# A change to a kernel

A Trainium2 kernel in Tile for eight cores. Each change is traced through the code before it is run; then its result is given, and at the end why.

## The inputs

From the reference program:

~~~python
kernel_name = 'mk_adj_ffn_d1_adj_r2_20ecc3'
~~~

The reference program's inputs, by name, type and shape, before any split over the cores:

~~~text
x: bfloat16 [128, 128, 128]
adj: bfloat16 [128, 128, 128]
L0_gnn_e_weight: bfloat16 [128, 128]
L0_gnn_Wx: bfloat16 [128, 128]
L0_gnn_Wh: bfloat16 [128, 128]
L0_gnn_b: bfloat16 [128]
L0_ffn_gate_w: bfloat16 [128, 16]
L0_ffn_gate_b: bfloat16 [16]
L0_ffn_w1: bfloat16 [16, 128, 256]
L0_ffn_b1: bfloat16 [16, 256]
L0_ffn_w2: bfloat16 [16, 256, 128]
L0_ffn_b2: bfloat16 [16, 128]
L0_ffn_gamma: bfloat16 [128]
L0_ffn_beta: bfloat16 [128]
~~~

## The kernel

This version passes the check below.

~~~python
import contextlib
from concourse import mybir, masks
import concourse.bass as bass
BF = mybir.dt.bfloat16
F32 = mybir.dt.float32
ALU = mybir.AluOpType
ACTF = mybir.ActivationFunctionType
ENG = mybir.EngineType
NB = 16
L = 128
D = 128
NE = 16
S = 8
NCH = L // S
SP_ = 32
NA = 10
NXP = 6
def input_shard_spec():
    cores = ("core_a", "core_b", "hbm")
    return {"x": (cores, None, None), "adj": (cores, None, None)}
def kernel(tc, ins, outs):
    nc = tc.nc
    x, adj = ins["x"], ins["adj"]
    out = outs[0]
    st = contextlib.ExitStack()
    with st:
        cst = st.enter_context(tc.tile_pool(name="cst", bufs=1))
        wk = st.enter_context(tc.tile_pool(name="wk", bufs=3))
        big = st.enter_context(tc.tile_pool(name="big", bufs=3))
        hp = st.enter_context(tc.tile_pool(name="hp", bufs=5))
        dr = st.enter_context(tc.tile_pool(name="dr", bufs=3, space=bass.MemoryType.DRAM))
        ppx = st.enter_context(tc.tile_pool(name="ppx", bufs=2, space=bass.MemoryType.PSUM))
        ppz = st.enter_context(tc.tile_pool(name="ppz", bufs=3, space=bass.MemoryType.PSUM))
        ppo = st.enter_context(tc.tile_pool(name="ppo", bufs=1, space=bass.MemoryType.PSUM))
        ppt = st.enter_context(tc.tile_pool(name="ppt", bufs=2, space=bass.MemoryType.PSUM))
        x_l = cst.tile([128, NB, D], BF, name="x_l")
        g_l = cst.tile([128, NB, L], BF, name="g_l")
        ew = cst.tile([128, 128], BF, name="ew")
        wx = cst.tile([128, 128], BF, name="wx")
        wh = cst.tile([128, 128], BF, name="wh")
        bvec = cst.tile([128, 1], BF, name="bvec")
        gw = cst.tile([128, NE], BF, name="gw")
        b2 = cst.tile([128, D], BF, name="b2")
        gam = cst.tile([128, D], BF, name="gam")
        bet = cst.tile([128, D], BF, name="bet")
        gbt = cst.tile([128, NE], BF, name="gbt")
        w1 = cst.tile([128, NE, 256], BF, name="w1")
        x_t = cst.tile([128, NCH, D], BF, name="x_t")
        w2 = cst.tile([128, NE, 2, D], BF, name="w2")
        for q in range(4):
            bs = slice(q * 4, q * 4 + 4)
            nc.sync.dma_start(out=x_l[:, bs, :], in_=x[bs].rearrange("b l d -> l b d"))
            nc.sync.dma_start(out=g_l[:, bs, :], in_=adj[bs].rearrange("b l d -> l b d"))
        nc.scalar.dma_start(out=ew[:], in_=ins["L0_gnn_e_weight"][:, :])
        nc.scalar.dma_start(out=wx[:], in_=ins["L0_gnn_Wx"][:, :])
        warm = cst.tile([128, 1], F32, name="warm")
        nc.vector.memset(warm[:], 0.0)
        nc.scalar.activation(warm[:], warm[:], ACTF.Tanh)
        nc.sync.dma_start(out=wh[:], in_=ins["L0_gnn_Wh"][:, :])
        nc.sync.dma_start(out=bvec[:], in_=ins["L0_gnn_b"][:].rearrange("(p o) -> p o", o=1))
        half = cst.tile([128, 4], F32, name="half")
        nc.gpsimd.memset(half[:], 0.5)
        nhalf = cst.tile([128, 1], F32, name="nhalf")
        nc.gpsimd.memset(nhalf[:], -0.5)
        idf = cst.tile([128, 128], F32, name="idf")
        masks.make_identity(nc, idf[:])
        cmat = cst.tile([128, 128], BF, name="cmat")
        nc.vector.tensor_scalar(cmat[:], idf[:], 1.0 / 128, None, ALU.subtract)
        h0 = cst.tile([128, NB], BF, name="h0")
        nc.vector.memset(h0[:], 0.0)
        ones = cst.tile([128, 512], BF, name="ones")
        nc.vector.memset(ones[:], 1.0)
        def rsq(o, v):
            nc.gpsimd.tensor_scalar(o, v, 1e-5, None, ALU.add)
            nc.gpsimd.tensor_tensor(o, o, nhalf[:], ALU.pow)
        W = cst.tile([128, 128], BF, name="W")
        xT = cst.tile([128, NCH, 128], BF, name="xT")
        P_sb = cst.tile([128, L, NB], BF, name="P_sb")
        p_e = ppt.tile([128, 128], F32, name="pt", tag="pt")
        nc.tensor.matmul(p_e[:], lhsT=ew[:], rhs=cmat[:], start=True, stop=True)
        ewT = cst.tile([128, 128], BF, name="ewT")
        nc.vector.tensor_copy(ewT[:], p_e[:])
        p_w = ppt.tile([128, 128], F32, name="pt", tag="pt")
        nc.tensor.matmul(p_w[:], lhsT=ewT[:], rhs=wx[:], start=True, stop=True)
        nc.vector.tensor_copy(W[:], p_w[:])
        pst = {}
        def prep_stats(q):
            mv = wk.tile([128, 4, 2], F32, name="mv", bufs=4)
            sums = wk.tile([128, 4], F32, name="sums", bufs=4)
            rs = wk.tile([128, 4], F32, name="rs", bufs=4)
            pst[q] = mv, sums, rs
            for j in range(4):
                b = q * 4 + j
                stt = wk.tile([128, 6], F32, name="stt", bufs=4)
                nc.vector.bn_stats(stt[:], x_l[:, b, :])
                nc.vector.bn_aggr(mv[:, j, :], stt[:])
            nc.gpsimd.tensor_scalar(rs[:], mv[:, :, 1], 1e-5, None, ALU.add)
            nc.gpsimd.tensor_tensor(rs[:], rs[:], half[:], ALU.pow)
            for j in range(4):
                b = q * 4 + j
                junk = wk.tile([128, L], BF, name="junk")
                nc.scalar.activation(junk[:], g_l[:, b, :], ACTF.Copy, accum_out=sums[:, j:j + 1])
        def prep_agg(q):
            bs = slice(q * 4, q * 4 + 4)
            mv, sums, rs = pst[q]
            ri = wk.tile([128, 4], F32, name="ri", bufs=4)
            nc.vector.scalar_tensor_tensor(ri[:], sums[:], 1e-7, rs[:], ALU.max, ALU.mult)
            rr = wk.tile([128, 4], F32, name="rr", bufs=4)
            nc.vector.reciprocal(rr[:], ri[:])
            pz = ppz.tile([128, 4, 128], F32, name="pz", tag="pz")
            xs = wk.tile([128, 4, D], BF, name="xs", bufs=4)
            nc.vector.tensor_tensor(xs[:], x_l[:, bs, :], rr[:].unsqueeze(2).to_broadcast([128, 4, D]), ALU.mult)
            for j in range(4):
                nc.tensor.matmul(pz[:, j, :], lhsT=xs[:, j, :], rhs=g_l[:, q * 4 + j, :], start=True, stop=True)
            if q < 3:
                nc.scalar.copy(P_sb[:, :, bs], pz[:].rearrange("p b m -> p m b"))
            else:
                nc.scalar.copy(P_sb[:, 0:SP_, bs], pz[:, :, 0:SP_].rearrange("p b m -> p m b"))
                nc.vector.tensor_copy(P_sb[:, SP_:, bs], pz[:, :, SP_:].rearrange("p b m -> p m b"))
        prep_stats(0)
        prep_stats(1)
        prep_agg(0)
        prep_stats(2)
        prep_agg(1)
        prep_stats(3)
        prep_agg(2)
        prep_agg(3)
        def ld_x(c):
            def f():
                nc.sync.dma_start(out=x_t[:, c, :], in_=x[:, c * S:(c + 1) * S, :].rearrange("b t d -> b (t d)"))
            return f
        for c in range(4):
            ld_x(c)()
        nc.sync.dma_start(out=gw[:], in_=ins["L0_ffn_gate_w"][:, :])
        nc.sync.dma_start(out=w1[:], in_=ins["L0_ffn_w1"].rearrange("e h f -> h e f"))
        nc.sync.dma_start(out=gbt[:], in_=ins["L0_ffn_gate_b"][:].partition_broadcast(128))
        nc.sync.dma_start(out=bet[:], in_=ins["L0_ffn_beta"][:].partition_broadcast(128))
        nc.sync.dma_start(out=w2[:], in_=ins["L0_ffn_w2"].rearrange("e (a p) h -> p e a h", p=128))
        nc.vector.memset(b2[:], 0.0)
        nc.sync.dma_start(out=b2[0:NE, :], in_=ins["L0_ffn_b2"][:, :])
        nc.sync.dma_start(out=gam[:], in_=ins["L0_ffn_gamma"][:].partition_broadcast(128))
        idb = cst.tile([128, 128], BF, name="idb")
        nc.vector.tensor_copy(idb[:], idf[:])
        bdiag = cst.tile([128, 128], BF, name="bdiag")
        nc.vector.tensor_scalar(bdiag[:], idf[:], bvec[:, 0:1], None, ALU.mult)
        amat = cst.tile([128, 128], BF, name="amat")
        nc.gpsimd.affine_select(out=amat[:], in_=idb[:], compare_op=ALU.is_ge, fill=-1.0, base=126,
                                pattern=[[0, 128]], channel_multiplier=-1)
        rmat = cst.tile([128, 128], BF, name="rmat")
        nc.vector.tensor_copy(rmat[:], idb[:])
        nc.vector.memset(rmat[:, 127:128], -1.0)
        nc.gpsimd.affine_select(out=rmat[:], in_=rmat[:], compare_op=ALU.is_ge, fill=0.0, base=126,
                                pattern=[[0, 128]], channel_multiplier=-1)
        Gp = [cst.tile([128, 128], BF, name=f"Gp{i}") for i in range(2)]
        xa = [cst.tile([128, 128], BF, name=f"xa{i}") for i in range(2)]
        for i in range(2):
            nc.vector.memset(Gp[i][:], 0.0)
            nc.vector.memset(xa[i][:], 1.0)
        w1a = cst.tile([128, NE, 256], BF, name="w1a")
        gh = cst.tile([128, NE], BF, name="gh")
        gl = cst.tile([128, NE], BF, name="gl")
        units = []
        def add(key, fn):
            units.append((key, len(units), fn))
        def aug_gate():
            p = ppt.tile([128, NE], F32, name="pt", tag="pt")
            nc.tensor.matmul(p[:], lhsT=cmat[:], rhs=gw[:], start=True, stop=True)
            nc.vector.tensor_copy(gh[:], p[:])
            nc.vector.tensor_tensor(gl[:], p[:], gh[:], ALU.subtract)
        def aug_w1(i):
            def f():
                p = ppz.tile([128, 512], F32, name="pz", tag="pz")
                nc.tensor.matmul(p[:], lhsT=amat[:], rhs=w1[:, 2 * i:2 * i + 2, :], start=True, stop=True)
                nc.vector.tensor_copy(w1a[:, 2 * i:2 * i + 2, :], p[:])
                if i == 7:
                    nc.sync.dma_start(out=w1a[127:128, :, :], in_=ins["L0_ffn_b1"].rearrange("(o e) f -> o e f", o=1))
            return f
        def tr_x(i):
            def f():
                p = ppz.tile([128, 4, 128], BF, name="pz", tag="pz")
                for j in range(4):
                    nc.tensor.transpose(p[:, j, :], x_t[:, 4 * i + j, :], idb[:])
                nc.vector.tensor_copy(xT[:, 4 * i:4 * i + 4, :], p[:])
            return f
        yT = {}
        psx = {}
        def scan_pre(k):
            def f():
                p = ppx.tile([128, SP_, NB], F32, name="px", tag="px")
                psx[k] = p
                nc.tensor.matmul(p[:], lhsT=W[:], rhs=P_sb[:, k * SP_:(k + 1) * SP_, :], start=True, stop=False,
                                 skip_group_check=True)
                nc.tensor.matmul(p[:], lhsT=bdiag[:], rhs=ones[:], start=False, stop=False, skip_group_check=True)
            return f
        def scan_step(t):
            def f():
                c, tl = divmod(t, S)
                if tl == 0:
                    yT[c] = big.tile([128, NB, S], BF, name="yT", bufs=4)
                if t == 0:
                    hprev = h0[:]
                else:
                    pc, ptl = divmod(t - 1, S)
                    hprev = yT[pc][:, :, ptl]
                ps = psx[t // SP_][:, t % SP_, :]
                nc.tensor.matmul(ps, lhsT=wh[:], rhs=hprev, start=False, stop=True, skip_group_check=True)
                nc.scalar.activation(yT[c][:, :, tl], ps, ACTF.Tanh)
            return f
        ev = [dr.tile([8, 128, D], BF, name=f"ev{c}", bufs=1) for c in range(NCH)]
        osb = [cst.tile([128, D], BF, name=f"osb{c}") for c in range(NCH)]
        env = {}
        cc = st.enter_context(tc.collective(replica_groups=[list(range(8))],
                                            shared_outs=[e[:] for e in ev], sems=8))
        def A1(c):
            def f():
                p = ppt.tile([128, 128], BF, name="pt", tag="pt")
                nc.tensor.transpose(p[:], yT[c][:].rearrange("p b t -> p (b t)"), idb[:])
                pg = ppt.tile([128, NE], F32, name="pt", tag="pt")
                yf = yT[c][:].rearrange("p b t -> p (b t)")
                nc.tensor.matmul(pg[:], lhsT=xT[:, c, :], rhs=gh[:], start=True, stop=False)
                nc.tensor.matmul(pg[:], lhsT=xT[:, c, :], rhs=gl[:], start=False, stop=False)
                nc.tensor.matmul(pg[:], lhsT=yf, rhs=gh[:], start=False, stop=False)
                nc.tensor.matmul(pg[:], lhsT=yf, rhs=gl[:], start=False, stop=True)
                x1 = wk.tile([128, D], F32, name="x1", bufs=5)
                nc.vector.tensor_tensor(x1[:], p[:], x_t[:, c, :], ALU.add)
                stt = wk.tile([128, 6], F32, name="st1")
                nc.vector.bn_stats(stt[:], x1[:])
                mv = wk.tile([128, 2], F32, name="mv1")
                nc.vector.bn_aggr(mv[:], stt[:])
                r = wk.tile([128, 1], F32, name="r1")
                rsq(r[:], mv[:, 1:2])
                lg = wk.tile([128, NE], F32, name="lg")
                nc.vector.scalar_tensor_tensor(lg[:], pg[:], r[:, 0:1], gbt[:], ALU.mult, ALU.add)
                mx = wk.tile([128, 8], F32, name="mx")
                nc.vector.max(mx[:], lg[:])
                ctr = wk.tile([128, 1], F32, name="ctr")
                nc.vector.tensor_scalar(ctr[:], mx[:, 0:1], mx[:, 1:2], -0.5, ALU.add, ALU.mult)
                th = wk.tile([128, NE], F32, name="th")
                nc.scalar.activation(th[:], lg[:], ACTF.Tanh, bias=ctr[:, 0:1])
                msk = wk.tile([128, NE], F32, name="msk")
                nc.vector.tensor_scalar(msk[:], lg[:], mx[:, 1:2], 0.5, ALU.is_ge, ALU.mult)
                nc.vector.scalar_tensor_tensor(Gp[c % 2][:, 0:NE], th[:], 1.0, msk[:], ALU.add, ALU.mult)
                xac = xa[c % 2]
                nc.vector.tensor_scalar(xac[:, 0:127], x1[:, 0:127], mv[:, 0:1], r[:, 0:1],
                                        ALU.subtract, ALU.mult)
                x1b = wk.tile([128, D], F32, name="x1b", bufs=5)
                nc.gpsimd.tensor_tensor(x1b[:], x1[:], bet[:], ALU.add)
                env[c] = dict(x1b=x1b)
            return f
        def A3(c):
            def f():
                p = ppt.tile([128, 128], BF, name="pt", tag="pt")
                nc.tensor.transpose(p[:], Gp[c % 2][:], idb[:])
                GT = big.tile([128, 128], BF, name="GT", bufs=5)
                nc.vector.tensor_copy(GT[:], p[:])
                env[c]["GT"] = GT
                wbc = big.tile([128, NE, 128], BF, name="wbc", bufs=3)
                env[c]["wbc"] = wbc
                scr = dr.tile([NE, 128], BF, name="scr")
                nc.sync.dma_start(out=scr[:], in_=GT[0:NE, :])
                nc.sync.dma_start(out=wbc[:].rearrange("p e t -> p (e t)"),
                                  in_=scr[:].rearrange("e t -> (e t)").partition_broadcast(128))
                p2 = ppt.tile([128, 128], BF, name="pt", tag="pt")
                nc.tensor.transpose(p2[:], xa[c % 2][:], idb[:])
                xaT = big.tile([128, 128], BF, name="xaT", bufs=5)
                nc.vector.tensor_copy(xaT[:], p2[:])
                env[c]["xaT"] = xaT
            return f
        def XS(c):
            def f():
                xs = big.tile([128, NA, 128], BF, name="xse", bufs=3)
                env[c]["xs"] = xs
                for en, a, b in ((nc.vector, 0, NA - NXP), (nc.gpsimd, NA - NXP, NA)):
                    en.tensor_tensor(xs[:, a:b, :], env[c]["wbc"][:, a:b, :],
                                     env[c]["xaT"][:].unsqueeze(1).to_broadcast([128, b - a, 128]), ALU.mult)
            return f
        ga = []
        for i in range(0, NA, 2):
            ga.append(("A", [(i, 0), (i, 1), (i + 1, 0), (i + 1, 1)]))
        d0 = NA
        gd = [("D", [(d0 + k, 0) for k in range(4)]), ("D", [(d0 + k, 1) for k in range(4)]),
              ("D", [(d0 + 4, 0), (d0 + 5, 0), (d0 + 4, 1), (d0 + 5, 1)])]
        groups = [gd[0], ga[0], gd[1], ga[1], ga[2], gd[2], ga[3], ga[4]]
        def Z(c, g):
            def f():
                kind, blk = groups[g]
                e_ = env[c]
                pz = ppz.tile([128, 4, 128], F32, name="pz", tag="pz")
                h = hp.tile([128, 4, 128], BF, name="h")
                e_["h", g] = h
                for j, (e, f_) in enumerate(blk):
                    rhs = e_["xaT"][:] if kind == "D" else e_["xs"][:, e, :]
                    nc.tensor.matmul(pz[:, j, :], lhsT=w1a[:, e, f_ * 128:(f_ + 1) * 128], rhs=rhs,
                                     start=True, stop=True)
                if kind == "A":
                    nc.scalar.activation(h[:, 0:2, :], pz[:, 0:2, :], ACTF.Relu)
                    nc.scalar.activation(h[:, 2:4, :], pz[:, 2:4, :], ACTF.Relu)
                else:
                    wbc = e_["wbc"]
                    e0 = blk[0][0]
                    if blk[0][1] == blk[3][1]:
                        nc.vector.scalar_tensor_tensor(h[:], pz[:], 0.0, wbc[:, e0:e0 + 4, :], ALU.max, ALU.mult)
                    else:
                        for k in range(2):
                            nc.vector.scalar_tensor_tensor(
                                h[:, 2 * k:2 * k + 2, :], pz[:, 2 * k:2 * k + 2, :], 0.0,
                                wbc[:, e0:e0 + 2, :], ALU.max, ALU.mult)
            return f
        def M2(c, g):
            def f():
                kind, blk = groups[g]
                e_ = env[c]
                if g == 0:
                    e_["po"] = ppo.tile([128, D], F32, name="po", tag="po")
                    nc.tensor.matmul(e_["po"][:], lhsT=e_["GT"][:], rhs=b2[:], start=True, stop=False)
                    nc.tensor.matmul(e_["po"][:], lhsT=e_["xaT"][:], rhs=rmat[:], start=False, stop=False)
                h = e_["h", g]
                for j, (e, f_) in enumerate(blk):
                    nc.tensor.matmul(e_["po"][:], lhsT=h[:, j, :], rhs=w2[:, e, f_, :],
                                     start=False, stop=(g == 7 and j == 3))
            return f
        def LN2(c):
            def f():
                e_ = env[c]
                y2 = wk.tile([128, D], F32, name="y2")
                nc.scalar.copy(y2[:], e_["po"][:])
                stt = wk.tile([128, 6], F32, name="st2")
                nc.vector.bn_stats(stt[:], y2[:])
                mv = wk.tile([128, 2], F32, name="mv2")
                nc.vector.bn_aggr(mv[:], stt[:])
                r = wk.tile([128, 1], F32, name="r2")
                rsq(r[:], mv[:, 1:2])
                o1 = wk.tile([128, D], F32, name="o1")
                nc.vector.scalar_tensor_tensor(o1[:], y2[:], mv[:, 0:1], gam[:], ALU.subtract, ALU.mult)
                nc.vector.scalar_tensor_tensor(osb[c][:], o1[:], r[:, 0:1], e_["x1b"][:], ALU.mult, ALU.add)
            return f
        pend = {}
        def SEND(c):
            def f():
                k = c // 2
                pend[k] = pend.get(k, 0) + cc.remote_dma_broadcast_einops(
                    ev[c][:], osb[c][:], remote_sem=cc.sems[k], repeat="R p f -> S R p f")
                if c % 2:
                    cc.wait_inc(cc.sems[k], pend[k], acquire=[ev[c - 1][:], ev[c][:]])
            return f
        def STORE(c):
            def f():
                nc.sync.dma_start(out=out[:, c * S:(c + 1) * S, :].rearrange("n t d -> n (t d)"),
                                  in_=ev[c][:].rearrange("r (b t) d -> (r b) (t d)", t=S))
            return f
        add(0.2, aug_gate)
        for i in range(4):
            add(0.3 + i * 8, tr_x(i))
            if i:
                for c in range(4 * i, 4 * i + 4):
                    add(0.4 + i * 4 + c * 0.1, ld_x(c))
        for i in range(8):
            add(1 + i * 0.6, aug_w1(i))
        TS, TF = 0.5, 5.0
        for k in range(L // SP_):
            add((k * SP_ - 6) * TS, scan_pre(k))
        for t in range(L):
            add(t * TS, scan_step(t))
        f0 = S * TS + 8.0
        for c in range(NCH):
            base = (c + 1) * S * TS
            fb = f0 + c * TF
            ab = max(base, fb - 12.0)
            add(ab + 0.01, A1(c))
            add(ab + 2.5, A3(c))
            add(max(ab + 7.5, fb - 3), XS(c))
            for g in range(8):
                add(fb + TF / 8 * g, Z(c, g))
                add(fb + TF / 8 * (g + 2.1), M2(c, g))
            add(fb + TF / 8 * 10.2, LN2(c))
            add(fb + TF / 8 * 10.3 + 2, SEND(c))
        units.sort(key=lambda u: (u[0], u[1]))
        for _, _, fn in units:
            if fn.__qualname__.find("scan_") >= 0:
                with tc.high_priority():
                    fn()
            else:
                fn()
        for c in range(NCH):
            STORE(c)()
~~~

## The check

Each version is built for the chip and then run in the instruction-level simulator with its race detector on. The run must end, and the outputs must be finite and agree with the reference within bounds. A version can fail by a data race, a semaphore race, a deadlock, NaN or inf, wrong values, a read of memory that it has not written, or a refusal by the build. The simulator fills memory that was never written with NaN and refuses most reads of bytes that still belong to an earlier tile. Tile gives a tile its slot at its first write; tiles of one tag take their slots in the order in which the code first writes them, while other ready work may be reordered; a deadlock over slots is found when the kernel is built.

## Change 1, to the kernel above

~~~diff
--- before.py
+++ after.py
@@ -14,7 +14,8 @@
 NCH = L // S
 SP_ = 32
 NA = 10
-NXP = 6
+NXP = 5
+NSEM = 16
 def input_shard_spec():
     cores = ("core_a", "core_b", "hbm")
     return {"x": (cores, None, None), "adj": (cores, None, None)}
@@ -24,6 +25,7 @@
     out = outs[0]
     st = contextlib.ExitStack()
     with st:
+        st.enter_context(tc.manual_schedule())
         cst = st.enter_context(tc.tile_pool(name="cst", bufs=1))
         wk = st.enter_context(tc.tile_pool(name="wk", bufs=3))
         big = st.enter_context(tc.tile_pool(name="big", bufs=3))
@@ -45,8 +47,13 @@
         bet = cst.tile([128, D], BF, name="bet")
         gbt = cst.tile([128, NE], BF, name="gbt")
         w1 = cst.tile([128, NE, 256], BF, name="w1")
+        w1a = cst.tile([128, NE, 256], BF, name="w1a")
         x_t = cst.tile([128, NCH, D], BF, name="x_t")
         w2 = cst.tile([128, NE, 2, D], BF, name="w2")
+        def ld_x(c):
+            def f():
+                nc.sync.dma_start(out=x_t[:, c, :], in_=x[:, c * S:(c + 1) * S, :].rearrange("b t d -> b (t d)"))
+            return f
         for q in range(4):
             bs = slice(q * 4, q * 4 + 4)
             nc.sync.dma_start(out=x_l[:, bs, :], in_=x[bs].rearrange("b l d -> l b d"))
@@ -56,50 +63,79 @@
         warm = cst.tile([128, 1], F32, name="warm")
         nc.vector.memset(warm[:], 0.0)
         nc.scalar.activation(warm[:], warm[:], ACTF.Tanh)
+        nc.sync.dma_start(out=bvec[:], in_=ins["L0_gnn_b"][:].rearrange("(p o) -> p o", o=1))
         nc.sync.dma_start(out=wh[:], in_=ins["L0_gnn_Wh"][:, :])
-        nc.sync.dma_start(out=bvec[:], in_=ins["L0_gnn_b"][:].rearrange("(p o) -> p o", o=1))
+        nc.sync.dma_start(out=gw[:], in_=ins["L0_ffn_gate_w"][:, :])
+        for c in range(4):
+            ld_x(c)()
+        nc.sync.dma_start(out=w1[:], in_=ins["L0_ffn_w1"].rearrange("e h f -> h e f"))
+        nc.sync.dma_start(out=w1a[127:128, :, :], in_=ins["L0_ffn_b1"].rearrange("(o e) f -> o e f", o=1))
+        nc.sync.dma_start(out=gbt[:], in_=ins["L0_ffn_gate_b"][:].partition_broadcast(128))
+        nc.sync.dma_start(out=bet[:], in_=ins["L0_ffn_beta"][:].partition_broadcast(128))
+        nc.sync.dma_start(out=w2[:], in_=ins["L0_ffn_w2"].rearrange("e (a p) h -> p e a h", p=128))
+        nc.vector.memset(b2[:], 0.0)
+        nc.sync.dma_start(out=b2[0:NE, :], in_=ins["L0_ffn_b2"][:, :])
+        nc.sync.dma_start(out=gam[:], in_=ins["L0_ffn_gamma"][:].partition_broadcast(128))
+        idf = cst.tile([128, 128], F32, name="idf")
+        masks.make_identity(nc, idf[:])
         half = cst.tile([128, 4], F32, name="half")
         nc.gpsimd.memset(half[:], 0.5)
         nhalf = cst.tile([128, 1], F32, name="nhalf")
         nc.gpsimd.memset(nhalf[:], -0.5)
-        idf = cst.tile([128, 128], F32, name="idf")
-        masks.make_identity(nc, idf[:])
-        cmat = cst.tile([128, 128], BF, name="cmat")
-        nc.vector.tensor_scalar(cmat[:], idf[:], 1.0 / 128, None, ALU.subtract)
         h0 = cst.tile([128, NB], BF, name="h0")
         nc.vector.memset(h0[:], 0.0)
         ones = cst.tile([128, 512], BF, name="ones")
         nc.vector.memset(ones[:], 1.0)
+        Gp = [cst.tile([128, 128], BF, name=f"Gp{i}") for i in range(2)]
+        xa = [cst.tile([128, 128], BF, name=f"xa{i}") for i in range(2)]
+        for i in range(2):
+            nc.vector.memset(Gp[i][:], 0.0)
+            nc.vector.memset(xa[i][:], 1.0)
+        cmat = cst.tile([128, 128], BF, name="cmat")
+        nc.vector.tensor_scalar(cmat[:], idf[:], 1.0 / 128, None, ALU.subtract)
+        idb = cst.tile([128, 128], BF, name="idb")
+        nc.vector.tensor_copy(idb[:], idf[:])
+        amat = cst.tile([128, 128], BF, name="amat")
+        nc.gpsimd.affine_select(out=amat[:], in_=idb[:], compare_op=ALU.is_ge, fill=-1.0, base=126,
+                                pattern=[[0, 128]], channel_multiplier=-1)
+        rmat = cst.tile([128, 128], BF, name="rmat")
+        nc.vector.tensor_copy(rmat[:], idb[:])
+        nc.vector.memset(rmat[:, 127:128], -1.0)
+        nc.gpsimd.affine_select(out=rmat[:], in_=rmat[:], compare_op=ALU.is_ge, fill=0.0, base=126,
+                                pattern=[[0, 128]], channel_multiplier=-1)
+        bdiag = cst.tile([128, 128], BF, name="bdiag")
+        gh = cst.tile([128, NE], BF, name="gh")
+        gl = cst.tile([128, NE], BF, name="gl")
+        W = cst.tile([128, 128], BF, name="W")
+        xT = cst.tile([128, NCH, 128], BF, name="xT")
+        P_sb = cst.tile([128, L, NB], BF, name="P_sb")
         def rsq(o, v):
             nc.gpsimd.tensor_scalar(o, v, 1e-5, None, ALU.add)
             nc.gpsimd.tensor_tensor(o, o, nhalf[:], ALU.pow)
-        W = cst.tile([128, 128], BF, name="W")
-        xT = cst.tile([128, NCH, 128], BF, name="xT")
-        P_sb = cst.tile([128, L, NB], BF, name="P_sb")
-        p_e = ppt.tile([128, 128], F32, name="pt", tag="pt")
-        nc.tensor.matmul(p_e[:], lhsT=ew[:], rhs=cmat[:], start=True, stop=True)
-        ewT = cst.tile([128, 128], BF, name="ewT")
-        nc.vector.tensor_copy(ewT[:], p_e[:])
-        p_w = ppt.tile([128, 128], F32, name="pt", tag="pt")
-        nc.tensor.matmul(p_w[:], lhsT=ewT[:], rhs=wx[:], start=True, stop=True)
-        nc.vector.tensor_copy(W[:], p_w[:])
         pst = {}
+        def fuse_w():
+            p_e = ppt.tile([128, 128], F32, name="pt", tag="pt")
+            nc.tensor.matmul(p_e[:], lhsT=ew[:], rhs=cmat[:], start=True, stop=True)
+            ewT = cst.tile([128, 128], BF, name="ewT")
+            nc.scalar.copy(ewT[:], p_e[:])
+            p_w = ppt.tile([128, 128], F32, name="pt", tag="pt")
+            nc.tensor.matmul(p_w[:], lhsT=ewT[:], rhs=wx[:], start=True, stop=True)
+            nc.scalar.copy(W[:], p_w[:])
         def prep_stats(q):
             mv = wk.tile([128, 4, 2], F32, name="mv", bufs=4)
             sums = wk.tile([128, 4], F32, name="sums", bufs=4)
             rs = wk.tile([128, 4], F32, name="rs", bufs=4)
             pst[q] = mv, sums, rs
+            stt = wk.tile([128, 4, 6], F32, name="stt", bufs=4)
             for j in range(4):
-                b = q * 4 + j
-                stt = wk.tile([128, 6], F32, name="stt", bufs=4)
-                nc.vector.bn_stats(stt[:], x_l[:, b, :])
-                nc.vector.bn_aggr(mv[:, j, :], stt[:])
+                nc.vector.bn_stats(stt[:, j, :], x_l[:, q * 4 + j, :])
+            for j in range(4):
+                nc.vector.bn_aggr(mv[:, j, :], stt[:, j, :])
             nc.gpsimd.tensor_scalar(rs[:], mv[:, :, 1], 1e-5, None, ALU.add)
             nc.gpsimd.tensor_tensor(rs[:], rs[:], half[:], ALU.pow)
             for j in range(4):
-                b = q * 4 + j
                 junk = wk.tile([128, L], BF, name="junk")
-                nc.scalar.activation(junk[:], g_l[:, b, :], ACTF.Copy, accum_out=sums[:, j:j + 1])
+                nc.scalar.activation(junk[:], g_l[:, q * 4 + j, :], ACTF.Copy, accum_out=sums[:, j:j + 1])
         def prep_agg(q):
             bs = slice(q * 4, q * 4 + 4)
             mv, sums, rs = pst[q]
@@ -117,48 +153,30 @@
             else:
                 nc.scalar.copy(P_sb[:, 0:SP_, bs], pz[:, :, 0:SP_].rearrange("p b m -> p m b"))
                 nc.vector.tensor_copy(P_sb[:, SP_:, bs], pz[:, :, SP_:].rearrange("p b m -> p m b"))
+        yT = {}
+        psx = {}
+        def scan_bias(k):
+            def f():
+                p = ppx.tile([128, SP_, NB], F32, name="px", tag="px")
+                psx[k] = p
+                nc.tensor.matmul(p[:], lhsT=bdiag[:], rhs=ones[:], start=True, stop=False, skip_group_check=True)
+            return f
+        def scan_pre(k, lo=0, hi=SP_):
+            def f():
+                nc.tensor.matmul(psx[k][:, lo:hi, :], lhsT=W[:], rhs=P_sb[:, k * SP_ + lo:k * SP_ + hi, :],
+                                 start=False, stop=False, skip_group_check=True)
+            return f
         prep_stats(0)
         prep_stats(1)
+        fuse_w()
         prep_agg(0)
         prep_stats(2)
         prep_agg(1)
         prep_stats(3)
+        nc.vector.tensor_scalar(bdiag[:], idf[:], bvec[:, 0:1], None, ALU.mult)
+        scan_bias(0)()
         prep_agg(2)
         prep_agg(3)
-        def ld_x(c):
-            def f():
-                nc.sync.dma_start(out=x_t[:, c, :], in_=x[:, c * S:(c + 1) * S, :].rearrange("b t d -> b (t d)"))
-            return f
-        for c in range(4):
-            ld_x(c)()
-        nc.sync.dma_start(out=gw[:], in_=ins["L0_ffn_gate_w"][:, :])
-        nc.sync.dma_start(out=w1[:], in_=ins["L0_ffn_w1"].rearrange("e h f -> h e f"))
-        nc.sync.dma_start(out=gbt[:], in_=ins["L0_ffn_gate_b"][:].partition_broadcast(128))
-        nc.sync.dma_start(out=bet[:], in_=ins["L0_ffn_beta"][:].partition_broadcast(128))
-        nc.sync.dma_start(out=w2[:], in_=ins["L0_ffn_w2"].rearrange("e (a p) h -> p e a h", p=128))
-        nc.vector.memset(b2[:], 0.0)
-        nc.sync.dma_start(out=b2[0:NE, :], in_=ins["L0_ffn_b2"][:, :])
-        nc.sync.dma_start(out=gam[:], in_=ins["L0_ffn_gamma"][:].partition_broadcast(128))
-        idb = cst.tile([128, 128], BF, name="idb")
-        nc.vector.tensor_copy(idb[:], idf[:])
-        bdiag = cst.tile([128, 128], BF, name="bdiag")
-        nc.vector.tensor_scalar(bdiag[:], idf[:], bvec[:, 0:1], None, ALU.mult)
-        amat = cst.tile([128, 128], BF, name="amat")
-        nc.gpsimd.affine_select(out=amat[:], in_=idb[:], compare_op=ALU.is_ge, fill=-1.0, base=126,
-                                pattern=[[0, 128]], channel_multiplier=-1)
-        rmat = cst.tile([128, 128], BF, name="rmat")
-        nc.vector.tensor_copy(rmat[:], idb[:])
-        nc.vector.memset(rmat[:, 127:128], -1.0)
-        nc.gpsimd.affine_select(out=rmat[:], in_=rmat[:], compare_op=ALU.is_ge, fill=0.0, base=126,
-                                pattern=[[0, 128]], channel_multiplier=-1)
-        Gp = [cst.tile([128, 128], BF, name=f"Gp{i}") for i in range(2)]
-        xa = [cst.tile([128, 128], BF, name=f"xa{i}") for i in range(2)]
-        for i in range(2):
-            nc.vector.memset(Gp[i][:], 0.0)
-            nc.vector.memset(xa[i][:], 1.0)
-        w1a = cst.tile([128, NE, 256], BF, name="w1a")
-        gh = cst.tile([128, NE], BF, name="gh")
-        gl = cst.tile([128, NE], BF, name="gl")
         units = []
         def add(key, fn):
             units.append((key, len(units), fn))
@@ -167,36 +185,23 @@
             nc.tensor.matmul(p[:], lhsT=cmat[:], rhs=gw[:], start=True, stop=True)
             nc.vector.tensor_copy(gh[:], p[:])
             nc.vector.tensor_tensor(gl[:], p[:], gh[:], ALU.subtract)
-        def aug_w1(i):
-            def f():
-                p = ppz.tile([128, 512], F32, name="pz", tag="pz")
-                nc.tensor.matmul(p[:], lhsT=amat[:], rhs=w1[:, 2 * i:2 * i + 2, :], start=True, stop=True)
-                nc.vector.tensor_copy(w1a[:, 2 * i:2 * i + 2, :], p[:])
-                if i == 7:
-                    nc.sync.dma_start(out=w1a[127:128, :, :], in_=ins["L0_ffn_b1"].rearrange("(o e) f -> o e f", o=1))
-            return f
-        def tr_x(i):
-            def f():
-                p = ppz.tile([128, 4, 128], BF, name="pz", tag="pz")
-                for j in range(4):
-                    nc.tensor.transpose(p[:, j, :], x_t[:, 4 * i + j, :], idb[:])
-                nc.vector.tensor_copy(xT[:, 4 * i:4 * i + 4, :], p[:])
-            return f
-        yT = {}
-        psx = {}
-        def scan_pre(k):
-            def f():
-                p = ppx.tile([128, SP_, NB], F32, name="px", tag="px")
-                psx[k] = p
-                nc.tensor.matmul(p[:], lhsT=W[:], rhs=P_sb[:, k * SP_:(k + 1) * SP_, :], start=True, stop=False,
-                                 skip_group_check=True)
-                nc.tensor.matmul(p[:], lhsT=bdiag[:], rhs=ones[:], start=False, stop=False, skip_group_check=True)
+        def aug_w1(e):
+            def f():
+                p = ppz.tile([128, 256], F32, name="pz", tag="pz")
+                nc.tensor.matmul(p[:], lhsT=amat[:], rhs=w1[:, e, :], start=True, stop=True)
+                nc.vector.tensor_copy(w1a[0:127, e, :], p[0:127, :])
+            return f
+        def tr_x(c):
+            def f():
+                p = ppt.tile([128, 128], BF, name="pt", tag="pt")
+                nc.tensor.transpose(p[:], x_t[:, c, :], idb[:])
+                nc.vector.tensor_copy(xT[:, c, :], p[:])
             return f
         def scan_step(t):
             def f():
                 c, tl = divmod(t, S)
                 if tl == 0:
-                    yT[c] = big.tile([128, NB, S], BF, name="yT", bufs=4)
+                    yT[c] = big.tile([128, NB, S], BF, name="yT", bufs=5)
                 if t == 0:
                     hprev = h0[:]
                 else:
@@ -208,71 +213,90 @@
             return f
         ev = [dr.tile([8, 128, D], BF, name=f"ev{c}", bufs=1) for c in range(NCH)]
         osb = [cst.tile([128, D], BF, name=f"osb{c}") for c in range(NCH)]
-        env = {}
+        env = {c: {} for c in range(NCH)}
+        po_all = ppo.tile([128, 2, D], F32, name="po")
         cc = st.enter_context(tc.collective(replica_groups=[list(range(8))],
-                                            shared_outs=[e[:] for e in ev], sems=8))
-        def A1(c):
-            def f():
+                                            shared_outs=[e[:] for e in ev], sems=NSEM))
+        def stage_a(c, ab):
+            e_ = env[c]
+            def a0():
                 p = ppt.tile([128, 128], BF, name="pt", tag="pt")
-                nc.tensor.transpose(p[:], yT[c][:].rearrange("p b t -> p (b t)"), idb[:])
+                yf = yT[c][:].rearrange("p b t -> p (b t)")
+                nc.tensor.transpose(p[:], yf, idb[:])
                 pg = ppt.tile([128, NE], F32, name="pt", tag="pt")
-                yf = yT[c][:].rearrange("p b t -> p (b t)")
                 nc.tensor.matmul(pg[:], lhsT=xT[:, c, :], rhs=gh[:], start=True, stop=False)
                 nc.tensor.matmul(pg[:], lhsT=xT[:, c, :], rhs=gl[:], start=False, stop=False)
                 nc.tensor.matmul(pg[:], lhsT=yf, rhs=gh[:], start=False, stop=False)
                 nc.tensor.matmul(pg[:], lhsT=yf, rhs=gl[:], start=False, stop=True)
-                x1 = wk.tile([128, D], F32, name="x1", bufs=5)
-                nc.vector.tensor_tensor(x1[:], p[:], x_t[:, c, :], ALU.add)
-                stt = wk.tile([128, 6], F32, name="st1")
-                nc.vector.bn_stats(stt[:], x1[:])
-                mv = wk.tile([128, 2], F32, name="mv1")
-                nc.vector.bn_aggr(mv[:], stt[:])
-                r = wk.tile([128, 1], F32, name="r1")
-                rsq(r[:], mv[:, 1:2])
-                lg = wk.tile([128, NE], F32, name="lg")
-                nc.vector.scalar_tensor_tensor(lg[:], pg[:], r[:, 0:1], gbt[:], ALU.mult, ALU.add)
-                mx = wk.tile([128, 8], F32, name="mx")
-                nc.vector.max(mx[:], lg[:])
-                ctr = wk.tile([128, 1], F32, name="ctr")
+                e_["p"], e_["pg"] = p, pg
+            def a1():
+                x1 = e_["x1"] = wk.tile([128, D], F32, name="x1", bufs=3)
+                nc.vector.tensor_tensor(x1[:], e_["p"][:], x_t[:, c, :], ALU.add)
+            def a2():
+                stt = e_["st"] = wk.tile([128, 6], F32, name="st1")
+                nc.vector.bn_stats(stt[:], e_["x1"][:])
+            def a3():
+                mv = e_["mv"] = wk.tile([128, 2], F32, name="mv1")
+                nc.vector.bn_aggr(mv[:], e_["st"][:])
+            def a4():
+                r = e_["r"] = wk.tile([128, 1], F32, name="r1")
+                rsq(r[:], e_["mv"][:, 1:2])
+            def a4b():
+                e_["x1b"] = wk.tile([128, D], F32, name="x1b", bufs=6)
+                nc.gpsimd.tensor_tensor(e_["x1b"][:], e_["x1"][:], bet[:], ALU.add)
+            def a5():
+                lg = e_["lg"] = wk.tile([128, NE], F32, name="lg")
+                nc.vector.scalar_tensor_tensor(lg[:], e_["pg"][:], e_["r"][:, 0:1], gbt[:], ALU.mult, ALU.add)
+            def a6():
+                mx = e_["mx"] = wk.tile([128, 8], F32, name="mx")
+                nc.vector.max(mx[:], e_["lg"][:])
+            def a7():
+                nc.vector.tensor_scalar(xa[c % 2][:, 0:127], e_["x1"][:, 0:127], e_["mv"][:, 0:1], e_["r"][:, 0:1],
+                                        ALU.subtract, ALU.mult)
+            def a8():
+                ctr = e_["ctr"] = wk.tile([128, 1], F32, name="ctr")
+                mx = e_["mx"]
                 nc.vector.tensor_scalar(ctr[:], mx[:, 0:1], mx[:, 1:2], -0.5, ALU.add, ALU.mult)
-                th = wk.tile([128, NE], F32, name="th")
-                nc.scalar.activation(th[:], lg[:], ACTF.Tanh, bias=ctr[:, 0:1])
-                msk = wk.tile([128, NE], F32, name="msk")
-                nc.vector.tensor_scalar(msk[:], lg[:], mx[:, 1:2], 0.5, ALU.is_ge, ALU.mult)
-                nc.vector.scalar_tensor_tensor(Gp[c % 2][:, 0:NE], th[:], 1.0, msk[:], ALU.add, ALU.mult)
-                xac = xa[c % 2]
-                nc.vector.tensor_scalar(xac[:, 0:127], x1[:, 0:127], mv[:, 0:1], r[:, 0:1],
-                                        ALU.subtract, ALU.mult)
-                x1b = wk.tile([128, D], F32, name="x1b", bufs=5)
-                nc.gpsimd.tensor_tensor(x1b[:], x1[:], bet[:], ALU.add)
-                env[c] = dict(x1b=x1b)
-            return f
-        def A3(c):
-            def f():
+            def a9():
+                msk = e_["msk"] = wk.tile([128, NE], F32, name="msk")
+                nc.vector.tensor_scalar(msk[:], e_["lg"][:], e_["mx"][:, 1:2], 0.5, ALU.is_ge, ALU.mult)
+            def a10():
+                th = e_["th"] = wk.tile([128, NE], F32, name="th")
+                nc.scalar.activation(th[:], e_["lg"][:], ACTF.Tanh, bias=e_["ctr"][:, 0:1])
+            def a11():
+                nc.vector.scalar_tensor_tensor(Gp[c % 2][:, 0:NE], e_["th"][:], 1.0, e_["msk"][:], ALU.add, ALU.mult)
+            def a12():
+                p2 = ppt.tile([128, 128], BF, name="pt", tag="pt")
+                nc.tensor.transpose(p2[:], xa[c % 2][:], idb[:])
+                e_["p2"] = p2
+            def a13():
+                e_["xaT"] = big.tile([128, 128], BF, name="xaT", bufs=5)
+                nc.scalar.copy(e_["xaT"][:], e_["p2"][:])
+            def a14():
                 p = ppt.tile([128, 128], BF, name="pt", tag="pt")
                 nc.tensor.transpose(p[:], Gp[c % 2][:], idb[:])
-                GT = big.tile([128, 128], BF, name="GT", bufs=5)
-                nc.vector.tensor_copy(GT[:], p[:])
-                env[c]["GT"] = GT
-                wbc = big.tile([128, NE, 128], BF, name="wbc", bufs=3)
-                env[c]["wbc"] = wbc
+                e_["p3"] = p
+            def a15():
+                e_["GT"] = big.tile([128, 128], BF, name="GT", bufs=5)
+                nc.scalar.copy(e_["GT"][:], e_["p3"][:])
+            def a16():
+                wbc = e_["wbc"] = big.tile([128, NE, 128], BF, name="wbc", bufs=3)
                 scr = dr.tile([NE, 128], BF, name="scr")
-                nc.sync.dma_start(out=scr[:], in_=GT[0:NE, :])
+                nc.sync.dma_start(out=scr[:], in_=e_["GT"][0:NE, :])
                 nc.sync.dma_start(out=wbc[:].rearrange("p e t -> p (e t)"),
                                   in_=scr[:].rearrange("e t -> (e t)").partition_broadcast(128))
-                p2 = ppt.tile([128, 128], BF, name="pt", tag="pt")
-                nc.tensor.transpose(p2[:], xa[c % 2][:], idb[:])
-                xaT = big.tile([128, 128], BF, name="xaT", bufs=5)
-                nc.vector.tensor_copy(xaT[:], p2[:])
-                env[c]["xaT"] = xaT
-            return f
-        def XS(c):
-            def f():
-                xs = big.tile([128, NA, 128], BF, name="xse", bufs=3)
-                env[c]["xs"] = xs
-                for en, a, b in ((nc.vector, 0, NA - NXP), (nc.gpsimd, NA - NXP, NA)):
-                    en.tensor_tensor(xs[:, a:b, :], env[c]["wbc"][:, a:b, :],
-                                     env[c]["xaT"][:].unsqueeze(1).to_broadcast([128, b - a, 128]), ALU.mult)
+            for d, f in ((0.05, a0), (0.4, a1), (0.65, a2), (0.95, a3), (1.15, a4), (1.9, a4b), (2.1, a5), (2.35, a6),
+                         (2.4, a7), (2.7, a8), (2.75, a9), (2.95, a10), (2.9, a12), (3.2, a13), (3.4, a11),
+                         (3.6, a14), (3.8, a15), (4.1, a16)):
+                add(ab + d, f)
+        def XS(c, i):
+            def f():
+                if i == 0:
+                    env[c]["xs"] = big.tile([128, NA, 128], BF, name="xse", bufs=2)
+                n = NA - NXP
+                en, a, b = ((nc.vector, 0, n), (nc.gpsimd, n, n + 2), (nc.gpsimd, n + 2, NA))[i]
+                en.tensor_tensor(env[c]["xs"][:, a:b, :], env[c]["wbc"][:, a:b, :],
+                                 env[c]["xaT"][:].unsqueeze(1).to_broadcast([128, b - a, 128]), ALU.mult)
             return f
         ga = []
         for i in range(0, NA, 2):
@@ -281,105 +305,116 @@
         gd = [("D", [(d0 + k, 0) for k in range(4)]), ("D", [(d0 + k, 1) for k in range(4)]),
               ("D", [(d0 + 4, 0), (d0 + 5, 0), (d0 + 4, 1), (d0 + 5, 1)])]
         groups = [gd[0], ga[0], gd[1], ga[1], ga[2], gd[2], ga[3], ga[4]]
-        def Z(c, g):
+        def Z(c, g, k):
             def f():
                 kind, blk = groups[g]
                 e_ = env[c]
-                pz = ppz.tile([128, 4, 128], F32, name="pz", tag="pz")
-                h = hp.tile([128, 4, 128], BF, name="h")
-                e_["h", g] = h
-                for j, (e, f_) in enumerate(blk):
+                if k == 0:
+                    e_["pz", g] = ppz.tile([128, 4, 128], F32, name="pz", tag="pz")
+                    e_["h", g] = hp.tile([128, 4, 128], BF, name="h")
+                pz, h = e_["pz", g], e_["h", g]
+                lo, hi = 2 * k, 2 * k + 2
+                for j in range(lo, hi):
+                    e, f_ = blk[j]
                     rhs = e_["xaT"][:] if kind == "D" else e_["xs"][:, e, :]
                     nc.tensor.matmul(pz[:, j, :], lhsT=w1a[:, e, f_ * 128:(f_ + 1) * 128], rhs=rhs,
                                      start=True, stop=True)
+                e0 = blk[0][0]
                 if kind == "A":
-                    nc.scalar.activation(h[:, 0:2, :], pz[:, 0:2, :], ACTF.Relu)
-                    nc.scalar.activation(h[:, 2:4, :], pz[:, 2:4, :], ACTF.Relu)
-                else:
-                    wbc = e_["wbc"]
-                    e0 = blk[0][0]
-                    if blk[0][1] == blk[3][1]:
-                        nc.vector.scalar_tensor_tensor(h[:], pz[:], 0.0, wbc[:, e0:e0 + 4, :], ALU.max, ALU.mult)
-                    else:
-                        for k in range(2):
-                            nc.vector.scalar_tensor_tensor(
-                                h[:, 2 * k:2 * k + 2, :], pz[:, 2 * k:2 * k + 2, :], 0.0,
-                                wbc[:, e0:e0 + 2, :], ALU.max, ALU.mult)
-            return f
-        def M2(c, g):
+                    nc.scalar.activation(h[:, lo:hi, :], pz[:, lo:hi, :], ACTF.Relu)
+                elif blk[0][1] != blk[3][1]:
+                    nc.vector.scalar_tensor_tensor(h[:, lo:hi, :], pz[:, lo:hi, :], 0.0,
+                                                   e_["wbc"][:, e0:e0 + 2, :], ALU.max, ALU.mult)
+                elif k == 1:
+                    nc.vector.scalar_tensor_tensor(h[:], pz[:], 0.0, e_["wbc"][:, e0:e0 + 4, :], ALU.max, ALU.mult)
+            return f
+        def M2(c, g, k):
             def f():
                 kind, blk = groups[g]
                 e_ = env[c]
-                if g == 0:
-                    e_["po"] = ppo.tile([128, D], F32, name="po", tag="po")
-                    nc.tensor.matmul(e_["po"][:], lhsT=e_["GT"][:], rhs=b2[:], start=True, stop=False)
-                    nc.tensor.matmul(e_["po"][:], lhsT=e_["xaT"][:], rhs=rmat[:], start=False, stop=False)
+                po = po_all[:, c % 2, :]
+                if g == 0 and k == 0:
+                    nc.tensor.matmul(po, lhsT=e_["GT"][:], rhs=b2[:], start=True, stop=False, skip_group_check=True)
+                    nc.tensor.matmul(po, lhsT=e_["xaT"][:], rhs=rmat[:], start=False, stop=False,
+                                     skip_group_check=True)
                 h = e_["h", g]
-                for j, (e, f_) in enumerate(blk):
-                    nc.tensor.matmul(e_["po"][:], lhsT=h[:, j, :], rhs=w2[:, e, f_, :],
-                                     start=False, stop=(g == 7 and j == 3))
-            return f
-        def LN2(c):
-            def f():
-                e_ = env[c]
-                y2 = wk.tile([128, D], F32, name="y2")
-                nc.scalar.copy(y2[:], e_["po"][:])
-                stt = wk.tile([128, 6], F32, name="st2")
-                nc.vector.bn_stats(stt[:], y2[:])
-                mv = wk.tile([128, 2], F32, name="mv2")
-                nc.vector.bn_aggr(mv[:], stt[:])
-                r = wk.tile([128, 1], F32, name="r2")
-                rsq(r[:], mv[:, 1:2])
-                o1 = wk.tile([128, D], F32, name="o1")
-                nc.vector.scalar_tensor_tensor(o1[:], y2[:], mv[:, 0:1], gam[:], ALU.subtract, ALU.mult)
-                nc.vector.scalar_tensor_tensor(osb[c][:], o1[:], r[:, 0:1], e_["x1b"][:], ALU.mult, ALU.add)
-            return f
+                for j in (2 * k, 2 * k + 1):
+                    e, f_ = blk[j]
+                    nc.tensor.matmul(po, lhsT=h[:, j, :], rhs=w2[:, e, f_, :],
+                                     start=False, stop=(g == 7 and j == 3), skip_group_check=True)
+            return f
+        def stage_o(c, lb):
+            e_ = env[c]
+            def l0():
+                y2 = e_["y2"] = wk.tile([128, D], F32, name="y2")
+                nc.scalar.copy(y2[:], po_all[:, c % 2, :])
+            def l1():
+                stt = e_["st2"] = wk.tile([128, 6], F32, name="st2")
+                nc.vector.bn_stats(stt[:], e_["y2"][:])
+            def l2():
+                mv = e_["mv2"] = wk.tile([128, 2], F32, name="mv2")
+                nc.vector.bn_aggr(mv[:], e_["st2"][:])
+            def l3():
+                r = e_["r2"] = wk.tile([128, 1], F32, name="r2")
+                rsq(r[:], e_["mv2"][:, 1:2])
+            def l4():
+                o1 = e_["o1"] = wk.tile([128, D], F32, name="o1")
+                nc.vector.scalar_tensor_tensor(o1[:], e_["y2"][:], e_["mv2"][:, 0:1], gam[:],
+                                               ALU.subtract, ALU.mult)
+            def l5():
+                nc.vector.scalar_tensor_tensor(osb[c][:], e_["o1"][:], e_["r2"][:, 0:1], e_["x1b"][:],
+                                               ALU.mult, ALU.add)
+            for d, f in ((0, l0), (0.3, l1), (0.65, l2), (0.85, l3), (0.9, l4), (1.65, l5), (2.0, SEND(c)),
+                         (6.5, STORE(c))):
+                add(lb + d, f)
         pend = {}
         def SEND(c):
             def f():
-                k = c // 2
+                k = c * NSEM // NCH
                 pend[k] = pend.get(k, 0) + cc.remote_dma_broadcast_einops(
                     ev[c][:], osb[c][:], remote_sem=cc.sems[k], repeat="R p f -> S R p f")
-                if c % 2:
-                    cc.wait_inc(cc.sems[k], pend[k], acquire=[ev[c - 1][:], ev[c][:]])
+                if c == NCH - 1 or (c + 1) * NSEM // NCH != k:
+                    cc.wait_inc(cc.sems[k], pend[k], acquire=[ev[d][:] for d in range(NCH) if d * NSEM // NCH == k])
             return f
         def STORE(c):
             def f():
                 nc.sync.dma_start(out=out[:, c * S:(c + 1) * S, :].rearrange("n t d -> n (t d)"),
                                   in_=ev[c][:].rearrange("r (b t) d -> (r b) (t d)", t=S))
             return f
-        add(0.2, aug_gate)
-        for i in range(4):
-            add(0.3 + i * 8, tr_x(i))
-            if i:
-                for c in range(4 * i, 4 * i + 4):
-                    add(0.4 + i * 4 + c * 0.1, ld_x(c))
-        for i in range(8):
-            add(1 + i * 0.6, aug_w1(i))
-        TS, TF = 0.5, 5.0
-        for k in range(L // SP_):
-            add((k * SP_ - 6) * TS, scan_pre(k))
+        TF = 5.1
+        T0 = 0.455
+        f0 = S * T0 + 9.8
+        n0 = int(f0 / T0)
+        t1 = (f0 + (NCH - 1) * TF - 11.5 - n0 * T0) / (L - n0)
+        def ts(n):
+            return n * T0 if n <= n0 else n0 * T0 + (n - n0) * t1
+        add(-0.5, scan_pre(0, 0, 8))
+        add(-0.1, scan_pre(0, 8, SP_))
+        add(-0.05, aug_gate)
+        for c in range(4):
+            add(0.1 + c * 0.3, tr_x(c))
+        for c in range(4, NCH):
+            add(ts(c * S) - 8, ld_x(c))
+            add(ts(c * S), tr_x(c))
+        for i in range(16):
+            add((1.5 + i * 0.45), aug_w1((i + 10) % 16))
+        for k in range(1, L // SP_):
+            add(ts(k * SP_) - 6, scan_bias(k))
+            add(ts(k * SP_) - 5, scan_pre(k))
         for t in range(L):
-            add(t * TS, scan_step(t))
-        f0 = S * TS + 8.0
+            add(ts(t), scan_step(t))
         for c in range(NCH):
-            base = (c + 1) * S * TS
             fb = f0 + c * TF
-            ab = max(base, fb - 12.0)
-            add(ab + 0.01, A1(c))
-            add(ab + 2.5, A3(c))
-            add(max(ab + 7.5, fb - 3), XS(c))
+            ab = max(ts((c + 1) * S), fb - 12.5)
+            stage_a(c, ab)
+            for i in range(3):
+                add(max(ab + 9.2, fb - 3) + 0.9 * max(0, i - 1), XS(c, i))
+            G8 = TF / 8
             for g in range(8):
-                add(fb + TF / 8 * g, Z(c, g))
-                add(fb + TF / 8 * (g + 2.1), M2(c, g))
-            add(fb + TF / 8 * 10.2, LN2(c))
-            add(fb + TF / 8 * 10.3 + 2, SEND(c))
+                for k in range(2):
+                    add(fb + G8 * (g + k / 2), Z(c, g, k))
+                    add(fb + G8 * (g + 2.65 + k / 2), M2(c, g, k))
+            stage_o(c, fb + G8 * 10.4)
         units.sort(key=lambda u: (u[0], u[1]))
         for _, _, fn in units:
-            if fn.__qualname__.find("scan_") >= 0:
-                with tc.high_priority():
-                    fn()
-            else:
-                fn()
-        for c in range(NCH):
-            STORE(c)()
+            fn()
~~~

### Trace

1. Hunks, in order.
   - Constants: `NXP` 6→5, `NSEM = 16`.
   - `st.enter_context(tc.manual_schedule())` is entered; `tc.high_priority()` goes.
   - Loads and constants move up. The `w1a[127:128]` DMA now precedes `aug_w1`.
   - `fuse_w` copies on ScalarE. `stt` becomes [128,4,6].
   - `scan_bias` now opens the px bank and `scan_pre` adds to it.
   - `aug_w1` runs per expert over partitions 0:127. `tr_x` runs per chunk in tag pt. yT gets 5 slots.
   - `A1`/`A3` split into `a0`..`a16`, and XS into 3 parts. xse gets 2 slots, x1 3, x1b 6.
   - Z/M2 are halved. `po_all` [128,2,D] is one PSUM tile.
   - LN2 splits into `l0`..`l5`. There is one semaphore per chunk, and STORE sits inside the unit list.

2. Key arithmetic. f0 = 3.64+9.8 = 13.44, n0 = 29, n0·T0 = 13.195, t1 = (13.44+76.5−11.5−13.195)/99 = 0.659. So ts(8)=3.64, ts(16)=7.28, ts(24)=10.92, ts(32)=15.17, ts(40)=20.44, ts(64)=36.26, ts(128)=78.44. ab(0)=3.64, ab(1)=7.28, ab(2)=max(10.92, 11.14)=11.14, ab(3)=16.24, ab(9)=46.84, ab(15)=78.44. fb(c)=13.44+5.1c and G8=0.6375.

3. Is px accumulation sound? `scan_bias(0)` writes 32·16 fp32 = 2 KiB, one whole bank, with `start=True`. `scan_pre(0,0,8)` (key −0.5) and `scan_pre(0,8,SP_)` (key −0.1) add with `start=False`, and step 0 has key 0. Every column's bit is set by the bias matmul, so all later writes add. For k=2 the bias has key 30.26 and needs the k=0 slot, whose last reader, step 31, has key 14.51. For k=1, 9.17 takes the second slot. The order closes this.

4. Do two po groups share one bank harmfully? `po_all` is 2·128·4 = 1 KiB. The Trainium skill's PSUM page states that a first matmul clears the bits of the whole 2 KiB bank per quadrant. M2(c,7,1) has key fb+10.15·G8, `l0` fb+10.4·G8, and M2(c+1,0,0) fb+10.65·G8. Both M2 units are matmuls, which complete in program order, so group c has taken its last add before c+1 clears the bits. Only bits are cleared, so the data waiting for `l0` survives.

5. What of ScalarE reading half c%2 while TensorE writes the other half? That is a same-bank collision if it overlaps. Both halves are one tile, and Tile's same-bank dependency within a tensor orders the pair: `l0(c)` is traced first, so M2(c+1,0,0) follows it. M2(c+2) comes to the same half a further 5.1 later.

6. Tag pt, two slots. `a0` writes p and pg; `a1` (+0.4) ends p, `a5` (+2.1) ends pg. `a12` (+2.9) writes p2, ended by `a13` (+3.2). `a14` (+3.6) writes p3, ended by `a15` (+3.8). `tr_x` is closed within its unit. tr_x(4) at 15.17 comes after a15(2) at 14.94, and tr_x(10) at 46.81 before a0(9) at 46.89.

7. Does a0(c+1) ever fall inside the preceding chunk's pair? c=0→1: a14(0) at 7.24, a0(1) at 7.33, a15(0) at 7.44. So pg of chunk 1 needs the slot of p3(0), whose reader is traced afterwards. c=1→2: a0(2) at 11.19, a15(1) at 11.08, clear. Later gaps are about 5.

8. Is that overlap a cycle? TensorE at pg waits for ScalarE's a15(0). That copy needs a14(0), earlier on TensorE. ScalarE work ahead of it is a13(0) and step 16 (7.28), both fed by TensorE work before a0(1). No ScalarE instruction between depends on pg, so the engines' queues make no cycle. Only a scheduler that placed instructions in one global order would stop here; the printed lines do not show that `manual_schedule` does. The general rule lets other ready work proceed. This stays the main residual risk.

9. Other rotating tags.
   - wbc (3): first write ab+4.1, last reader Z(c,5,1) at fb+3.5. wbc(3) at 20.34 against wbc(0)'s end 16.95; steady state fb+6.9 against fb+3.5.
   - xse (2): ends fb+4.78, next use of the slot from fb+7.2.
   - h (5): ends g+3.15, reused at g+5. pz (3): ends half a step after it begins.
   - x1b (6): about 18.9 units of life against 30.6. xaT and GT are shorter.
   - yT (5): a0(c) comes well before ts(8(c+5)).

   None inverts.

10. Are operands written before they are read? `XS` i=2 for c=0 has key 13.74, and experts 7–9 are first read in group 4 (expert 7 is in ga[3], group 6). Correction: ga[3] holds experts 6 and 7 and ga[4] 8 and 9, groups 6 and 7, so the first such read is at 17.27. For c=15, XS parts have keys 87.64 to 88.54 before fb=89.94. Parts 0:5, 5:7 and 7:10 cover ten experts.

11. w1a: the DMA writes partition 127 and `aug_w1` writes `w1a[0:127, e, :]`, disjoint bytes. `(i + 10) % 16` covers all sixteen, ending at key 8.25, before Z at 13.44. ld_x(4) has key 7.17 and tr_x(4) 15.17. `aug_gate` (−0.05) precedes a0. `bvec` is loaded before `bdiag` is formed. PSUM stays at 2+3+1+2 = 8 banks.

12. Legality: the new ScalarE copies read PSUM into SBUF, which is allowed. GpSimd operands (`rsq`, x1b, XS) are all SBUF. The bf16 PSUM writes are transposes of the input dtype.

13. Semaphores: k = c·16//16 = c, one send each, and `(c + 1) * NSEM // NCH != k` holds every time, so each SEND waits once on its own total and acquires ev[c]. No two chunks' increments can meet one wait. STORE(c), 4.5 later, reads ev[c] after that acquire. Across cores, STORE(c) needs only each peer's SEND(c), which precedes its own STORE(c), so no ring forms.

14. Weighing: the riskiest access is pg of chunk 1 taking p3(0)'s slot, closed by a15(0) depending only on earlier TensorE work. The shared po bank is closed by the keys 10.15 < 10.4 < 10.65. The forecast is a pass, with a build-time slot deadlock as the chief alternative.

Verdict before the run: it passes the check (chance of passing: 70 in 100).

### Result

The version passed the check.

## Why change 1 passed

A near version failed with a data race:

~~~text
concourse.bass_interp.WorkerRaceCondition: Worker process crashed during simulation: 1 (exit code 1), 2 (exit code 1), 3 (exit code 1), 6 (exit code 1), 7 (exit code 1), 8 (exit code 1)
Worker 1 raised bass_rust.RaceCondition: Multi-core race on ev0_351: prior op issued by core 5, current op issued by core 0 (detected on core 0)
READ(ev0_351) without proper synchronization with prior op WRITE(ev0_351) that updates collective_0_88 to 2, but this READ only waited on collective_0_88 >= 0. The current op is SDMA packets on HWDGE queue of SP (qSPDynamicHW) engines 0,1,2,3,4,5,6,7,8,9,10,11,12,13,14,15 (#36 on engine 0).
[cut]
~~~

From that version to this one:

~~~diff
--- before.py
+++ after.py
@@ -16,5 +16,5 @@
 NA = 10
 NXP = 5
-NSEM = 8
+NSEM = 16
 def input_shard_spec():
     cores = ("core_a", "core_b", "hbm")
~~~

The easiest place to break was `STORE(c)` reading `ev[c]`, which other cores write. `stage_o` puts `SEND(c)` at +2.0 and `STORE(c)` at +6.5, while the next chunk's units come `TF = 5.1` later.

By the settled tool rule, `cc.wait_inc` executes nothing by default. It declares a count, and of the accesses to the buffers in `acquire=` only later ones wait for it. So the declaration for `ev[c]` must be traced before `STORE(c)`.

With `NSEM = 8`, k is c//2 and the condition `(c + 1) * NSEM // NCH != k` is false for even c. The declaration covering ev0 then comes in `SEND(1)`, at 5.1 + 2.0 = 7.1 on chunk 0's scale, after `STORE(0)` at 6.5. The near run reports exactly this: a READ of ev0 on SP's queue against core 5's write, which "only waited on collective_0_88 >= 0".

With `NSEM = 16`, k equals c and the condition holds for every chunk. Each `SEND(c)` declares its own total with `acquire=[ev[c]]`, and `STORE(c)` waits for it. The passing kernel before the change also used `sems=8`, but traced every STORE after all units, so each declaration came first.

On a chip. No chip run of this version is shown, and a pass in the simulator leaves that open.

The trace in hindsight. Step 13 decided it: one count per chunk, declared in `SEND(c)` before `STORE(c)`. It did not work out what 8 semaphores would do.

Step 13 says "each SEND waits once on its own total"; by the tool rule SEND only declares the count, and `STORE(c)` is what waits.

Step 10 says of experts 7–9 "the first such read is at 17.27". That is `Z(0,6,0)`, which reads expert 6; expert 7 is first read by `Z(0,6,1)`, at 13.44 + 0.6375·6.5 = 17.58. Its conclusion stands.

The pass settles step 8's doubt: `manual_schedule` built without a slot deadlock. That step rested on unseen builder behaviour.

To carry over. When stores of collectively written buffers move in among the sends, check for each chunk that the `wait_inc` acquiring its buffer is traced before its store, especially where several chunks share one semaphore.
